# A change to a kernel

A Trainium2 kernel in raw Bass. Each change is traced through the code before it is run; then its result is given, and at the end why.

## The inputs

From the reference program:

~~~python
kernel_name = 'mk_macaron_d2_jaxref_r8_a08d59'
~~~

The reference program's inputs, by name, type and shape:

~~~text
L0_attn_x: float32 [8, 256, 256]
L0_attn_W_in: float32 [1024, 256]
L0_attn_conv_w: float32 [512, 4]
L0_attn_conv_b: float32 [512]
L0_attn_Wx: float32 [160, 512]
L0_attn_dt_ln_w: float32 [128]
L0_attn_b_ln_w: float32 [16]
L0_attn_c_ln_w: float32 [16]
L0_attn_Wdt: float32 [512, 128]
L0_attn_dt_bias: float32 [512]
L0_attn_A: float32 [512, 16]
L0_attn_D: float32 [512]
L0_attn_Wout: float32 [256, 512]
L0_ffn_gate_w: float32 [16, 256]
L0_ffn_w13: float32 [16, 352, 256]
L0_ffn_w2: float32 [16, 256, 176]
L0_ffn_sw13: float32 [704, 256]
L0_ffn_sw2: float32 [256, 352]
L1_attn_Wq: float32 [256, 256]
L1_attn_bq: float32 [256]
L1_attn_Wk: float32 [256, 256]
L1_attn_bk: float32 [256]
L1_attn_Wv: float32 [256, 256]
L1_attn_bv: float32 [256]
L1_attn_Wo: float32 [256, 256]
L1_attn_bo: float32 [256]
L1_ffn_SU_ug: float32 [256]
L1_ffn_SU_dp: float32 [1024]
L1_ffn_Wscale_ug: float32 [2048]
L1_ffn_Wscale_dp: float32 [256]
L1_ffn_W_up: float32 [1024, 256]
L1_ffn_W_gate: float32 [1024, 256]
L1_ffn_W_down: float32 [256, 1024]
~~~

## The kernel

This version passes the check below. Parts that the changes do not touch are left out, as marked.

~~~python
from contextlib import ExitStack
import numpy as np
import concourse.bass as bass
from concourse import mybir
F32 = mybir.dt.float32
F32R = mybir.dt.float32r
ALU = mybir.AluOpType
ACT = mybir.ActivationFunctionType
AX_X = mybir.AxisListType.X
P = 128
BATCH, SEQ, HID = 8, 256, 256
TOK = BATCH * SEQ
TILES = TOK // P
CHUNK = 512
# ... lines 15 to 29 left out
class Sem:
    def __init__(self, k, name, per=0, credit=0, passes=0, total=0):
        self.per, self.key = per, k.kind + name
        key = self.key
        if key in k.used:
            self.sem, self.base = k.used[key]
        else:
            self.sem, self.base = k.ctx.enter_context(k.nc.semaphore(key)), credit
            if credit:
                k.credits.append(self)
        k.used[key] = self.sem, self.base + (total or passes * per)
    def at(self, count, it=0):
        v = it * self.per + (count + self.base)
        assert not isinstance(v, int) or v > 0, (self.key, count, it)
        return v
class Kern:
    def __init__(self, nc, ctx):
        self.nc, self.ctx, self.kind, self.credits, self.used = nc, ctx, "", [], {}
        self.base = 20480
        self.psum = ctx.enter_context(nc.psum_tensor("psum", [P, 8, 512], F32))
        self.X = self.keep("X", [P, TILES, HID])
# ... lines 51 to 61 left out
        self.nm = self.keep("mean_rstd", [P, 2, 2])
        self.half = self.keep("minus_half", [P, 16])
        self.gw = self.keep("gate_w_raw", [P, KB, NEXP])
        self.gwp = self.keep("gate_w_parts", [P, KB, 2 * NEXP], F32R)
        self.lgT = self.keep("logitsT_parts", [2 * NEXP, CHUNK])
        self.fold = self.keep("add_parts", [2 * NEXP, NEXP])
        self.lg = self.keep("logits", [P, TILES, NEXP])
        self.ex = self.keep("exps", [P, TILES, NEXP])
        self.mx = self.keep("top8", [P, TILES, 8])
        self.rest = self.keep("not_chosen", [P, TILES, NEXP])
        self.red = self.keep("row_stats", [P, TILES])
# ... lines 73 to 79 left out
    def at(self, name, shape, dt, off):
        return self.nc.alloc_sbuf_tensor_at(name, list(shape), dt, offset=off)
    def keep(self, name, shape, dt=F32):
        t = self.at(name, shape, dt, self.base)
        self.base += -(-4 * int(np.prod(shape[1:])) // 32) * 32
        return t
# ... lines 86 to 96 left out
    at = tile * P
# ... lines 98 to 114 left out
class Tail:
# ... lines 116 to 171 left out
    def bank(self, p=1):
# ... lines 173 to 189 left out
    def pe(self, e, c, slot):
        k, p = self.k, slot // 2
        if slot in (0, 2) and self.back:
            if slot == 0:
                e.wait_ge(self.src_ready.sem, self.src_ready.at(1, c))
            elif not self.two:
# ... lines 196 to 219 left out
    def act(self, e, c, slot):
        k, p = self.k, slot // 2
        if slot in (0, 2) and c < self.by_act:
            e.wait_ge(self.s_rs.sem, self.s_rs.at(p + 1, c))
            for j in range(2):
                m = e.activation(k.xst[:, p, j, :], k.X[:, c * 4 + 2 * p + j, :], ACT.Identity,
                                 bias=k.nm[:, p, j:j + 1], scale=k.rs[:, p, j:j + 1])
            m.then_inc(self.s_xs.sem, 1)
        if slot in (1, 3) and not self.last:
            e.wait_ge(self.s_fw.sem, self.s_fw.at(p + 1, c))
            e.activation(k.xH[:, :, bass.ds(c * CHUNK + p * 256, 256)],
                         self.bank(p).rearrange("p (k t) -> p k t", k=KB), ACT.Copy).then_inc(self.s_xH.sem, 1)
# ... lines 232 to 242 left out
        for kb in range(KB):
# ... lines 244 to 261 left out
    def keep_logits(self, e, c, bank):
        e.wait_ge(self.r_lgT.sem, self.r_lgT.at(1, c))
        e.activation(self.k.lgT[:], bank[0:2 * NEXP, :], ACT.Copy).then_inc(self.r_lgTs.sem, 1)
# ... lines 265 to 268 left out
    def gates_hi(self, e, c, bank):
        e.wait_ge(self.r_cT.sem, self.r_cT.at(1, c))
        e.activation(self.k.gate[:, bass.ds(c * CHUNK, CHUNK)], bank[0:NEXP, :], ACT.Copy).then_inc(self.r_cH.sem, 1)
    def choose(self, e, c, bank, part=None):
        k, t = self.k, 4 * self.n
        n = [(0, 2, 3 + 2 * t)[part or 0]]
# ... lines 275 to 277 left out
        def step(ins, wait=True):
# ... lines 279 to 282 left out
        if part in (None, 0):
            over = red.unsqueeze(2).broadcast_to([P, t, NEXP])
            e.wait_ge(self.r_lg.sem, self.r_lg.at(1, c))
            logits = bank[:, 0:t * NEXP].rearrange("p (j x) -> p j x", j=t)
            step(e.tensor_reduce(red, logits, AX_X, ALU.max))
            step(e.tensor_tensor(lg, logits, over, ALU.subtract), wait=(part is None))
        if part == 0:
            return
        if part in (None, 1):
# ... lines 292 to 298 left out
            for j in range(t):
                if j == 0:
                    k.own(e)
                step(e.match_replace(rest[:, j, :], mx[:, j, :], ex[:, j, :], 0.0), wait=(part is None and j == t - 1))
        if part == 1:
# ... lines 304 to 306 left out
        step(e.tensor_reduce(all6, lg, AX_X, ALU.add))
        step(e.tensor_scalar(all6, all6, 1e-20, None, ALU.add))
        step(e.reciprocal(inv, all6))
        step(e.tensor_tensor(lg, lg, inv.unsqueeze(2).broadcast_to([P, t, NEXP]), ALU.mult))
        assert n[0] == self.r_v.per, n[0]
    def store_gates(self, e, table, chunks=range(NCH)):
        for c in chunks:
            cols = slice(c * CHUNK, (c + 1) * CHUNK)
            e.wait_ge(self.r_cH.sem, self.r_cH.at(1, c))
            e.dma_start(table[:, cols], self.k.gate[:, cols]).then_inc(self.r_gd[c].sem, 16)
        for c in chunks:
            e.wait_ge(self.r_gd[c].sem, self.r_gd[c].at(16))
    def sync(self, e):
# ... lines 320 to 323 left out
        for p in range(2):
            e.wait_ge(self.s_add.sem, self.s_add.at(p + 1, NCH - 1))
            rows = slice((TILES - 4 + 2 * p) * P, (TILES - 2 + 2 * p) * P)
# ... lines 327 to 329 left out
    def pool(self, e, c, slot):
        if slot in (0, 2) and not self.last:
# ... lines 332 to 336 left out
            if c < self.by_act:
                e.tensor_tensor(k.rs[:, p, :], k.rs[:, p, :], k.half[:, 0:2], ALU.pow).then_inc(self.s_pw.sem, 1)
                e.wait_ge(self.s_pw.sem, self.s_pw.at(2 * p + 1, c))
                e.tensor_tensor(k.nm[:, p, :], k.mv[:, p, :, 0], k.rs[:, p, :], ALU.mult).then_inc(self.s_pw.sem, 1)
                e.wait_ge(self.s_pw.sem, self.s_pw.at(2 * p + 2, c))
                e.tensor_scalar(k.nm[:, p, :], k.nm[:, p, :], -1.0, None, ALU.mult).then_inc(self.s_rs.sem, 1)
# ... lines 343 to 375 left out
    def low(self, e, c, p):
# ... lines 377 to 380 left out
        cols = bass.ds(c * CHUNK + p * 256, 256)
        e.tensor_tensor(k.xL[:, :, cols], self.bank(p).rearrange("p (k t) -> p k t", k=KB),
                        k.xH[:, :, cols].bitcast(F32), ALU.subtract).then_inc(self.s_xL.sem, 1)
    def both(self, e, c, p):
        k, cols = self.k, bass.ds(c * CHUNK + p * 256, 256)
        e.wait_ge(self.s_fw.sem, self.s_fw.at(p + 1, c))
        e.tensor_copy(k.xH[:, :, cols], self.bank(p).rearrange("p (k t) -> p k t", k=KB)).then_inc(self.s_xH.sem, 1)
# ... lines 388 to 398 left out
class Glu:
    WCOLS = 2 * KB * P + HID
    PIECES = 5
# ... lines 402 to 412 left out
    def __init__(self, k, tag, sizes, pack, gates, before, tail, handed=False):
# ... lines 414 to 419 left out
        self.before, self.tail = before, tail
        k.kind = "glu_"
        self.steps = [(g, c, t) for g, n in enumerate(sizes) for c in range(NCH) for t in range(n)]
        self.index = {at: j for j, at in enumerate(self.steps)}
        self.N = N = len(self.steps)
# ... lines 425 to 471 left out
    def used(self, n):
        for g, size in enumerate(self.sizes):
# ... lines 474 to 501 left out
    def piece(self, e, j):
# ... lines 503 to 506 left out
        at, cols = i % self.PIECES, slice(c * CHUNK, (c + 1) * CHUNK)
# ... lines 508 to 513 left out
        for lo, hi, x in cuts:
            row = ones if x is None else table[x, cols]
            e.dma_start(self.gp[lo:hi, at, :], row.partition_broadcast(hi - lo)).then_inc(self.s_gp[at].sem, 16)
    def sync(self, e, meanwhile=None):
        if self.guest:
            self.clear(e)
        elif self.prev:
# ... lines 521 to 543 left out
    def gu(self, e, j):
# ... lines 545 to 552 left out
        cols = slice(c * CHUNK, (c + 1) * CHUNK)
        for half in range(2):
            for kb in range(KB):
                w = slice((half * KB + kb) * P, (half * KB + kb + 1) * P)
                m = three(e, k.psum[:, b + half, :], self.wH[slot][:, w], self.wL[slot][:, w],
                          k.xH[:, kb, cols], k.xL[:, kb, cols], kb == 0, kb == KB - 1)
            m.then_inc((self.s_gu if half else self.s_gs).sem, 1)
    def down(self, e, j):
# ... lines 561 to 564 left out
        w, slot, end = slice(2 * KB * P, 2 * KB * P + HID), self.tile(j) % self.G, t == self.sizes[g] - 1
        for n in range(4):
            rows = slice(n * P, (n + 1) * P)
# ... lines 568 to 613 left out
    def split_hi(self, e, n):
# ... lines 615 to 620 left out
        e.activation(self.wH[t][:], self.raw[:, r, :], ACT.Copy).then_inc(self.s_wH.sem, 1)
# ... lines 622 to 632 left out
    def scalar(self, e):
# ... lines 634 to 636 left out
        for j in range(self.N):
# ... lines 638 to 648 left out
            e.activation(self.hH[:, b, :], self.hb[:, b, :], ACT.Copy).then_inc(self.s_hH.sem, 1)
# ... lines 650 to 656 left out
            elif self.hands and j == self.N - 2:
# ... lines 658 to 660 left out
        elif not (self.hands or self.lends):
            self.tail.final(self.tail.act, e, self.next and self.next.lead_act)
    def take(self, e, n):
# ... lines 664 to 669 left out
        for p in range(2):
            if by_half and p == 0:
                e.wait_ge(self.s_half.sem, self.s_half.at(1))
            elif by_half:
# ... lines 674 to 680 left out
    def vector(self, e):
# ... lines 682 to 685 left out
        for j in range(self.N):
# ... lines 687 to 728 left out
            elif self.hands and j == self.N - 2:
# ... lines 730 to 733 left out
        elif not (self.hands or self.lends):
            self.tail.final(self.tail.dve, e, self.next and self.next.lead_dve)
class Entry:
# ... lines 737 to 753 left out
    def pe(self, e, j):
        t, ps = self.tail, self.k.psum
# ... lines 756 to 760 left out
        if j in self.LOGITS:
# ... lines 762 to 765 left out
            elif c:
# ... lines 767 to 779 left out
        t, ps = self.tail, self.k.psum
# ... lines 781 to 815 left out
    def dve_late(self, e, j):
# ... lines 817 to 822 left out
        for part in range(3):
            if j - part in self.TURN:
                c = self.TURN[j - part]
                t.choose(e, c, self.bank(c), part)
# ... lines 827 to 833 left out
class Reentry(Entry):
# ... lines 835 to 837 left out
    def pe(self, e, j):
# ... lines 839 to 841 left out
        elif j + 2 < self.PAIRS:
# ... lines 843 to 851 left out
class Scan:
    UNITS = 2 * NST
    N = NCH * UNITS
# ... lines 855 to 868 left out
    def __init__(self, k, tag, ins, before, tail, table):
        self.k, self.ins, self.before, self.tail, self.table = k, ins, before, tail, table
        k.kind = tag
        self.s_load, self.s_wh, self.s_wl = Sem(k, "load"), Sem(k, "wh"), Sem(k, "wl")
        self.s_one, self.s_zero, self.s_diag = Sem(k, "one"), Sem(k, "zero"), Sem(k, "diag")
# ... lines 874 to 877 left out
        self.s_ms, self.s_ln, self.s_rt, self.s_nm = Sem(k, "ms"), Sem(k, "ln"), Sem(k, "rt"), Sem(k, "nm")
# ... lines 879 to 890 left out
        for q in range(self.N):
            it = self.job(q)
# ... lines 893 to 898 left out
        self.sq = [new(f"squares{i}", [n, CHUNK]) for i, n in enumerate(self.NORM)]
        self.wt = [new(f"weighted{i}", [n, CHUNK]) for i, n in enumerate(self.NORM)]
# ... lines 901 to 910 left out
        at = a.off
# ... lines 912 to 916 left out
        self.hp = new("conv_in", [P, 2, 2, SEQ + KCONV - 1])
# ... lines 918 to 939 left out
    def job(self, q):
        c, r = divmod(q, self.UNITS)
        name, ahead, *half = self.JOBS.get(r, (None, 0))
        if c == NCH - 1 and r in self.LAST:
            name, ahead, *half = self.LAST[r]
        if c == 0 and r in self.START:
            name, ahead, *half = self.START[r]
        part = half[0] if half else None
        return (name, c + ahead, part) if name and 0 <= c + ahead < NCH else None
# ... lines 949 to 984 left out
    def early(self, e):
        e.wait_ge(self.s_load.sem, 16 * self.LOADS)
        w, step = self.raw.shape[1] // 4, self.PACE
        for n in range(4):
            if n % 2 == 0:
                e.wait_ge(self.prev.s_hL.sem, self.prev.s_hL.at(step + 1))
                step += 1
            e.tensor_copy(self.wH[:, n * w:(n + 1) * w], self.raw[:, n * w:(n + 1) * w]).then_inc(self.s_wh.sem, 1)
        e.wait_ge(self.s_wh.sem, self.s_wh.at(4))
        for n in range(4):
            if n % 2 == 0:
                e.wait_ge(self.prev.s_hL.sem, self.prev.s_hL.at(step + 1))
                step += 1
            e.tensor_tensor(self.wL[:, n * w:(n + 1) * w], self.raw[:, n * w:(n + 1) * w],
                            self.wH[:, n * w:(n + 1) * w].bitcast(F32), ALU.subtract).then_inc(self.s_wl.sem, 1)
        e.memset(self.mean[0][:], 1.0 / RANK).then_inc(self.s_one.sem, 1)
        e.memset(self.eps[:], EPS).then_inc(self.s_one.sem, 1)
        e.memset(self.hp[:, :, :, 0:KCONV - 1], 0.0).then_inc(self.s_one.sem, 1)
        for m in range(IB):
            e.wait_ge(self.prev.s_hL.sem, self.prev.s_hL.at(step + 1))
            step += 1
            for tap in range(KCONV):
                e.tensor_scalar(self.taps[:, m, tap, :], self.k.ident[:], self.cw[:, m, tap:tap + 1], None,
                                ALU.mult).then_inc(self.s_diag.sem, 1)
        for m in range(IB):
            e.tensor_scalar(self.Dd[:, m, :], self.k.ident[:], self.D[:, m:m + 1], None,
                            ALU.mult).then_inc(self.s_diag.sem, 1)
    def pool(self, e):
        def inputs(q):
# ... lines 1014 to 1021 left out
            e.tensor_tensor(self.st[q % self.NBUF][:], self.dtu[:, 2 * h:2 * h + 2, :],
                            self.Bs[:, q % self.RING, :].unsqueeze(1).broadcast_to([P, 2, CHUNK]),
# ... lines 1024 to 1059 left out
    def lost(self, e, c, h):
        b, m = 2 * c + h, slice(2 * h, 2 * h + 2)
# ... lines 1062 to 1064 left out
    def step(self, e, c, h):
        b, m = 2 * c + h, slice(2 * h, 2 * h + 2)
# ... lines 1067 to 1069 left out
    def times_u(self, e, c, h):
        b, m = 2 * c + h, slice(2 * h, 2 * h + 2)
# ... lines 1072 to 1080 left out
    def first_steps(self, e):
        m = slice(0, 2)
# ... lines 1083 to 1092 left out
    def vacant(self, e, prior):
# ... lines 1094 to 1099 left out
        elif name[0] == "h":
            e.wait_ge(self.s_hp.sem, self.s_hp.at(4 * c + i + 1))
        elif name[0] == "v":
            e.wait_ge(self.s_u.sem, self.s_u.at(4 * c + i + 1))
        elif name[0] == "g":
            e.wait_ge(self.s_sg.sem, self.s_sg.at(4 * c + i + 1))
        elif name[0:2] == "xp":
            e.wait_ge(self.s_xw.sem, self.s_xw.at(2 * c + i + 1))
        elif name[0:2] == "ms":
            e.wait_ge(self.s_ln.sem, self.s_ln.at(2 * c + i + 1))
        elif name[0:2] == "dt":
            e.wait_ge(self.s_relu.sem, self.s_relu.at(4 * c + i + 1))
        elif name[0:3] == "out":
            e.wait_ge(self.tail.s_add.sem, self.tail.s_add.at(i + 1, c))
        elif name[0:2] == "ln":
            e.wait_ge(self.tail.s_xL.sem, self.tail.s_xL.at(i + 1, c))
    def tensor(self, e):
        k, ps = self.k, self.k.psum
        def project(c, m, bank):
            cols = slice(c * CHUNK, (c + 1) * CHUNK)
            self.before.ready(e, c)
            for kb in range(KB):
                w = slice(kb * 2 * IN + m * P, kb * 2 * IN + (m + 1) * P)
                x = three(e, ps[:, bank, :], self.wH[:, w], self.wL[:, w], k.xH[:, kb, cols], k.xL[:, kb, cols],
                          kb == 0, kb == KB - 1)
            return x
        def conv(c, m, bank, part):
            e.wait_ge(self.s_hp.sem, self.s_hp.at(4 * c + m + 1))
            for tap in range(2 * part, 2 * part + 2):
                x = e.matmul(ps[:, bank, :].rearrange("p (s t) -> p s t", s=2), self.taps[:, m, tap, :],
                             self.hp[:, m % 2, :, tap:tap + SEQ], start=(tap == 0), stop=(tap == KCONV - 1))
            if part:
                x.then_inc(self.s_cv.sem, 1)
        def x_proj(c, i, bank, part):
            a, n = ((0, RANK), (RANK, 2 * NST))[i]
            for ib in range(2 * part, 2 * part + 2):
# ... lines 1136 to 1138 left out
            if part:
# ... lines 1140 to 1148 left out
        def output(c, p, bank, part):
            e.wait_ge(self.s_yg.sem, self.s_yg.at(2 * c + 2))
            for j in range(2) if part is None else (part,):
                rows = slice((2 * p + j) * P, (2 * p + j + 1) * P)
# ... lines 1153 to 1156 left out
        def job(it, bank):
            name, c, part = it
            if part != 1:
                self.vacant(e, self.prior[name, c])
            i = int(name[-1])
            if name[0] == "h":
                project(c, i, bank).then_inc(self.s_hin.sem, 1)
            elif name[0] == "g":
                project(c, IB + i, bank).then_inc(self.s_gin.sem, 1)
            elif name[0] == "v":
                conv(c, i, bank, part)
            elif name[0:2] == "xp":
                x_proj(c, i, bank, part)
            elif name[0:2] == "ms":
                mean(c, i, bank)
            elif name[0:2] == "dt":
                times(c, i, bank)
            elif name[0:3] == "out":
                output(c, i, bank, part)
            else:
                self.tail.home = ps[:, bank, :]
                self.tail.pe(e, c, 2 * i + 1)
                self.tail.home = None
        def begin():
# ... lines 1181 to 1186 left out
            for ib in range(IB):
                e.wait_ge(self.s_u.sem, self.s_u.at(ib + 1))
                for i, (a, n) in enumerate(((0, RANK), (RANK, 2 * NST))):
# ... lines 1190 to 1202 left out
            e.matmul(ps[:, self.BANK, :], self.pick[:, 0:1].broadcast_to([P, P]), self.bc[:, 0, :], start=True,
                     stop=True).then_inc(self.s_b0.sem, 1)
            e.wait_ge(self.s_relu.sem, self.s_relu.at(2))
        def spread(q):
# ... lines 1207 to 1210 left out
            e.matmul(ps[:, 6, :], self.pick[:, x:x + 1].broadcast_to([P, P]), self.bc[:, c % 2, :], start=True,
# ... lines 1212 to 1214 left out
        for q in range(self.N):
# ... lines 1216 to 1227 left out
            if self.job(q):
                job(self.job(q), self.BANK)
# ... lines 1230 to 1234 left out
        for i, bank in enumerate(self.ENDS):
            job((f"out{i}", NCH - 1, None), bank)
        if not self.next:
            self.tail.final(self.tail.pe, e)
    def scalar(self, e):
        k, ps = self.k, self.k.psum
# ... lines 1241 to 1243 left out
        def first_tap(i):
            e.wait_ge(self.s_hp.sem, self.s_hp.at(i + 1))
            e.activation(self.u(0, i).rearrange("p (s t) -> p s t", s=2), self.hp[:, i % 2, :, 0:SEQ], ACT.Copy,
                         scale=self.cw[:, i, 0:1]).then_inc(self.s_tap0.sem, 1)
        def weighted(c, i, bank):
            e.activation(self.wt[i][:], ps[0:self.NORM[i], bank, :], ACT.Copy,
                         scale=self.lnw[i][:]).then_inc(self.s_xw.sem, 1)
        def take(it, bank):
# ... lines 1252 to 1256 left out
            if name[0] == "h":
# ... lines 1258 to 1260 left out
                e.activation(self.hp[:, i % 2, :, KCONV - 1:], ps[:, bank, :].rearrange("p (s t) -> p s t", s=2),
                             ACT.Copy).then_inc(self.s_hp.sem, 1)
            elif name[0] == "v":
# ... lines 1264 to 1272 left out
            elif name[0] == "g":
# ... lines 1274 to 1278 left out
            elif name[0:2] == "xp":
# ... lines 1280 to 1289 left out
            elif name[0:2] == "ms":
# ... lines 1291 to 1295 left out
            elif name[0:2] == "dt":
# ... lines 1297 to 1304 left out
            elif name[0:2] == "ln":
# ... lines 1306 to 1308 left out
        def log(c, h):
# ... lines 1310 to 1313 left out
            e.activation(self.t[:], self.ax[:], ACT.Copy, bias=1.0).then_inc(self.s_w.sem, 1)
# ... lines 1315 to 1318 left out
            if b:
                e.wait_ge(self.s_l.sem, self.s_l.at(b + 1))
                e.activation(self.t[:], self.t[:], ACT.Copy, bias=-1.0).then_inc(self.s_w1.sem, 1)
# ... lines 1322 to 1335 left out
        def rows_hi(c):
# ... lines 1337 to 1339 left out
            e.activation(self.bc[0:2 * NST, c % 2, :], self.wt[1][:], ACT.Copy).then_inc(self.s_bH.sem, 1)
        e.wait_ge(self.s_one.sem, self.s_one.at(3))
        self.prev.freed(e)
        for it, bank in ((("h0", 0), 0), (("h1", 0), 1), (("v0", 0), None), (("h2", 0), 2), (("v1", 0), None),
                         (("h3", 0), 3), (("v2", 0), None), (("v3", 0), None)):
# ... lines 1345 to 1358 left out
        for q in range(self.N):
# ... lines 1360 to 1362 left out
            if q and self.job(q - 1):
                take(self.job(q - 1), self.BANK)
# ... lines 1365 to 1376 left out
    def vector(self, e):
        k, ps = self.k, self.k.psum
        def convolve(i):
# ... lines 1380 to 1382 left out
            for tap in range(1, KCONV):
                x, w = self.hp[:, i % 2, :, tap:tap + SEQ], self.cw[:, i, tap:tap + 1]
# ... lines 1385 to 1394 left out
        def weigh(q):
# ... lines 1396 to 1398 left out
            e.tensor_tensor(st[:], st[:], ps[:, 6, :].unsqueeze(1).broadcast_to([P, 2, CHUNK]), ALU.mult).then_inc(self.s_z.sem, 1)
        def gate(c, h):
            b, m = 2 * c + h, slice(2 * h, 2 * h + 2)
# ... lines 1402 to 1406 left out
        def add(c, p, bank=self.BANK):
# ... lines 1408 to 1418 left out
        for b in range(2):
            e.tensor_copy(self.bc[64:P, b, :], self.eye[64:P, 0:1].broadcast_to([64, CHUNK]))
# ... lines 1421 to 1437 left out
        e.tensor_tensor(self.st[0][:], self.dtu[:, 0:2, :], ps[:, self.BANK, :].unsqueeze(1).broadcast_to([P, 2, CHUNK]),
# ... lines 1439 to 1458 left out
class Attention:
    UNITS = 8
    N = NCH * UNITS
# ... lines 1462 to 1466 left out
    def __init__(self, k, tag, ins, before, tail, rows, fixed):
        self.k, self.ins, self.before, self.tail = k, ins, before, tail
        self.rows, self.fixed = rows, fixed
        k.kind = tag
        self.s_load, self.s_wh, self.s_wl = Sem(k, "load"), Sem(k, "wh"), Sem(k, "wl")
        self.s_fix, self.s_kept, self.s_fill = Sem(k, "fix"), Sem(k, "kept"), Sem(k, "fill")
        self.s_one, self.s_bo = Sem(k, "one"), Sem(k, "bo")
        self.s_in, self.s_hi, self.s_lo = Sem(k, "in"), Sem(k, "hi"), Sem(k, "lo")
# ... lines 1475 to 1484 stand in the diff
        for c in range(NCH):
            for u in range(self.UNITS):
                for slot in range(2):
                    job = self.job(c, u, slot)
                    if job and job[0][0:2] != "ln":
                        self.prior[job], last = last, job
# ... lines 1491 to 1493 left out
        self.pt = new("pT", [P, 2, 3, CHUNK])
        self.p0, self.p1 = new("p0", [P, 3, 4, P]), new("p1", [P, 3, 4, SEQ])
# ... lines 1496 to 1508 left out
        self.mask, self.one = new("mask", [P, P], F32R), new("ident_r", [P, P], F32R)
# ... lines 1510 to 1512 left out
        self.nm = new("neg_max", [P, 3, 8])
# ... lines 1514 to 1522 left out
    def job(self, c, u, slot):
        name, ahead = self.JOBS.get((u, slot), (None, 0))
        if not name or name == "v1" and c == 0 or name == "out1" and c == 0 or c + ahead >= NCH:
            return None
        return name, c + ahead
# ... lines 1528 to 1531 left out
    def head(self, y, g):
        half, x = y // 2, 2 * g + y % 2
        return slice(64 * half, 64 * half + self.ROWS), x
    def weight(self, which, kb):
        at = (which * KB + kb) * HID
        return self.wH[:, at:at + HID], self.wL[:, at:at + HID]
    def read(self, e):
        e.wait_ge(self.s_pv.sem, self.s_pv.at(self.N))
# ... lines 1540 to 1543 left out
    def guest(self, part, e, c, slot):
        tail, c = self.norm_of(c)
        tail.home = self.k.psum[:, self.NORM, :]
        {"pe": tail.pe, "both": tail.both}[part](e, c, slot)
        tail.home = None
    def load(self, e):
        i = self.ins
        for n, w in enumerate(("Wq", "Wk", "Wv", "Wo")):
            e.dma_start(self.raw[:, n * KB * HID:(n + 1) * KB * HID], i[w]).then_inc(self.s_load.sem, 16)
        for dst, name in ((self.mraw, "mask"), (self.bq, "bq"), (self.bk, "bk"), (self.bv, "bv"), (self.fix[0], "fixed")):
            e.dma_start(dst[:], i[name]).then_inc(self.s_load.sem, 16)
        e.dma_start(self.bo[:], i["bo"].partition_broadcast(P)).then_inc(self.s_load.sem, 16)
    def sync(self, e):
# ... lines 1557 to 1564 left out
        for kb in range(KB):
            for half in range(2):
                r = 64 * half + 3 * HD
                e.dma_start(self.st[0][r:r + 2, kb, :, :].bitcast(F32),
                            self.fixed[0][32:34, :].unsqueeze(1).broadcast_to([2, 4, CHUNK])
# ... lines 1570 to 1574 left out
        for c in range(NCH):
            for kb in range(KB):
                n = KB * c + kb
                for i in range(2):
                    e.wait_ge(self.s_lo.sem, self.s_lo.at(2 * n + i + 1))
                    for part, tile in enumerate((self.stH, self.stL)):
                        e.dma_start(self.rows[part, i, c, kb * P:(kb + 1) * P, :],
                                    tile[:, i, :].bitcast(F32)).then_inc(self.s_row[i].sem, 16)
# ... lines 1583 to 1589 stand in the diff
                            at = 64 * half + r
                            e.dma_start(self.st[i][at:at + HD, kb, :, :].bitcast(F32), src[half]).then_inc(self.s_stack[i][kb].sem, 16)
        if self.tail.last:
            self.tail.sync(e)
    def pool(self, e):
        def bias(c):
            e.wait_ge(self.before.s_xs.sem, self.before.s_xs.at(2, c))
            x = self.k.X[:, 4 * c:4 * c + 4, :]
            e.tensor_tensor(x, x, self.bo[:].unsqueeze(1).broadcast_to([P, 4, HID]), ALU.add).then_inc(self.s_bo.sem, 1)
        def divide(n):
            e.wait_ge(self.s_rec.sem, self.s_rec.at(n + 1))
            r = n % 3
            for at, p, w in ((0, self.p0[:, r, :, :], P), (4, self.p1[:, r, :, :], SEQ)):
                m = e.tensor_tensor(p, p, self.rec[:, r, at:at + 4].unsqueeze(2).broadcast_to([P, 4, w]), ALU.mult)
# ... lines 1604 to 1619 left out
    def vacant(self, e, job):
        name, c = self.prior[job]
# ... lines 1622 to 1624 left out
        elif name in ("v0", "v1"):
# ... lines 1626 to 1631 left out
    def project(self, e, name, c, bank):
        k, which, kb = self.k, "qk".index(name[0]), int(name[1])
        cols = slice(c * CHUNK, (c + 1) * CHUNK)
        self.before.ready(e, c)
        for b in range(KB):
            wH, wL = (w[:, kb * P:(kb + 1) * P] for w in self.weight(which, b))
            m = three(e, k.psum[:, bank, :], wH, wL, k.xH[:, b, cols], k.xL[:, b, cols], b == 0, b == KB - 1)
# ... lines 1639 to 1647 left out
    def tensor(self, e):
        k, ps = self.k, self.k.psum
        def values(c, p, bank):
            self.before.ready(e, c)
            for j in range(2):
                cols = slice(c * CHUNK + (2 * p + j) * P, c * CHUNK + (2 * p + j + 1) * P)
                for b in range(KB):
                    m = three(e, ps[:, bank, j * HID:(j + 1) * HID], k.xH[:, b, cols], k.xL[:, b, cols],
                              *self.weight(2, b), j == 0 and b == 0, j == 1 and b == KB - 1)
            m.then_inc(self.s_vp.sem, 1)
        def output(c, p):
            e.wait_ge(self.s_oL.sem, self.s_oL.at(4 * c + p + 3))
            for j in range(2):
                cols = slice((2 * p + j) * P, (2 * p + j + 1) * P)
                for b in range(KB):
                    m = three(e, ps[:, self.BANK, j * HID:(j + 1) * HID], self.oH[:, b, cols], self.oL[:, b, cols],
                              *self.weight(3, b), j == 0 and b == 0, j == 1 and b == KB - 1)
            m.then_inc(self.s_out.sem, 1)
        def job(c, u, slot):
            it = self.job(c, u, slot)
            if not it:
                return
            self.vacant(e, it)
            name, c = it
            n = int(name[-1])
            if name[0] in "qk":
                self.project(e, name, c, self.BANK)
            elif name[0] == "v":
                values(c, n, self.BANK)
            else:
                output(c, n)
# ... lines 1679 to 1699 stand in the diff
                                kk[r, kb, x, b * SEQ:(b + 1) * SEQ], start=(y % 2 == 0), stop=False)
# ... lines 1701 to 1732 stand in the diff
                    elif x % 2:
                        block = self.p1[:, n % 3, 2 * t + x // 2, 0:P]
                    else:
                        block = self.p0[:, n % 3, 2 * t + x // 2, :]
                    m = e.transpose(ps[:, 3 + t, x * P:(x + 1) * P], block, k.ident[:])
                m.then_inc(self.s_T.sem, 1)
        def weigh(n):
            c, kb, b, g = self.unit(n)
            e.wait_ge(self.s_v.sem, self.s_v.at(2 * c + b + 1))
            if n > 1 and g == 0:
                e.wait_ge(self.s_oL.sem, self.s_oL.at(n // 2))
# ... lines 1744 to 1752 stand in the diff
                        m = e.matmul(ps[at:at + 32, 6, 0:SEQ], v, self.pt[:, n % 2, x // 2, x % 2 * SEQ:(x % 2 + 1) * SEQ],
                                     start=(g == 0), stop=False)
                    else:
                        m = e.matmul(ps[at:at + 32, 6, P:SEQ], v, self.pt[:, n % 2, 2, x * P:(x + 1) * P],
# ... lines 1757 to 1783 stand in the diff
        self.vacant(e, ("out1", c))
        output(c, 1)
    def beside_act(self, e, j):
        W = KB * HID
        if j == 12:
            e.wait_ge(self.s_load.sem, self.s_load.at(16 * self.LOADS))
            e.activation(self.wH[:, 0:W], self.raw[:, 0:W], ACT.Copy, scale=HD ** -0.5)
        if j == 13:
            e.activation(self.wH[:, W:], self.raw[:, W:], ACT.Copy).then_inc(self.s_wh.sem, 1)
# ... lines 1793 to 1796 left out
    def beside_dve(self, e, j):
        W = KB * HID
        if j == 13:
            e.wait_ge(self.s_load.sem, self.s_load.at(16 * self.LOADS))
            e.tensor_scalar(self.bqs[:], self.bq[:], HD ** -0.5, None, ALU.mult)
            e.tensor_copy(self.mask[:], self.mraw[:])
            e.tensor_copy(self.one[:], self.k.ident[:])
# ... lines 1804 to 1818 left out
        n, i, kb = self.block(name, c), "qk".index(name[0]), int(name[1])
# ... lines 1820 to 1826 left out
        n, i, kb = self.block(name, c), "qk".index(name[0]), int(name[1])
# ... lines 1828 to 1831 left out
    def scalar(self, e):
        k, ps = self.k, self.k.psum
        def values_out(c, p, bank):
            e.wait_ge(self.s_vp.sem, self.s_vp.at(2 * c + p + 1))
            if c:
                e.wait_ge(self.s_pv.sem, self.s_pv.at(8 * c - 2 + 2 * p))
# ... lines 1838 to 1840 left out
            e.activation(v, ps[:, bank, :].rearrange("p (a z d) -> p a z d", z=2, d=HD), ACT.Copy).then_inc(self.s_v.sem, 1)
        def out_hi(m):
            c, kb, b, _ = self.unit(2 * m + 1)
            e.wait_ge(self.s_pv.sem, self.s_pv.at(2 * m + 2))
            if c:
                e.wait_ge(self.s_out.sem, self.s_out.at(2 * c - 1 + b))
            e.activation(self.oH[:, kb, b * SEQ:(b + 1) * SEQ], ps[:, 6, 0:SEQ], ACT.Identity,
                         bias=self.bv[:, kb:kb + 1]).then_inc(self.s_oH.sem, 1)
        def job(c, u, slot):
            it = self.job(c, u, slot)
            if not it:
                return
            name, c = it
            n = int(name[-1])
            if name[0] in "qk":
                self.rows_hi(e, name, c, self.BANK)
            elif name[0] == "v":
                values_out(c, n, self.BANK)
        def exps(n, part):
            if part == 0:
                e.wait_ge(self.s_nA.sem, self.s_nA.at(n + 1))
                if n >= 3:
                    e.wait_ge(self.s_T.sem, self.s_T.at(3 * n - 6))
                    e.wait_ge(self.s_rec.sem, self.s_rec.at(n - 2))
                for x in range(4):
                    m = e.activation(self.p0[:, n % 3, x, :], ps[:, 0, x * P:(x + 1) * P], ACT.Exp,
# ... lines 1867 to 1882 stand in the diff
        self.rows_hi(e, "q1", 0, 3)
        self.rows_hi(e, "k1", 0, 4)
        exps(1, 0)
        exps(1, 1)
        values_out(0, 0, 5)
        values_out(0, 1, self.BANK)
        for n in range(self.N):
            c, u = divmod(n, self.UNITS)
            if n + 2 < self.N:
                exps(n + 2, 0)
# ... lines 1893 to 1906 stand in the diff
        k, ps = self.k, self.k.psum
        def out_lo(m):
            c, kb, b, _ = self.unit(2 * m + 1)
            e.wait_ge(self.s_oH.sem, self.s_oH.at(m + 1))
            at = slice(b * SEQ, (b + 1) * SEQ)
            e.scalar_tensor_tensor(self.oL[:, kb, at], ps[:, 6, 0:SEQ], self.bv[:, kb:kb + 1],
# ... lines 1913 to 1918 left out
        def job(c, u, slot):
            it = self.job(c, u, slot)
            if not it:
                return
            name, c = it
            n = int(name[-1])
            if name[0] in "qk":
                self.rows_lo(e, name, c, self.BANK)
            elif name[0:3] == "out":
                add(c, n)
            elif name[0:2] == "ln":
                self.guest("both", e, c, n)
        def first(n):
            e.wait_ge(self.s_SA.sem, self.s_SA.at(n + 1))
# ... lines 1933 to 1951 stand in the diff
                tail.stats(e, tc, u // 4)
            if u in (1, 5):
                tail.norm(e, tc, u // 4)
        first(0)
        second(0)
# ... lines 1957 to 1961 left out
        for n in range(self.N):
            c, u = divmod(n, self.UNITS)
            if n + 1 < self.N:
                recip(n + 1)
            if n + 2 < self.N:
                first(n + 2)
            if n + 2 < self.N:
# ... lines 1969 to 1975 stand in the diff
            if n == self.N - 2:
                self.next.early_lo(e, 0)
        self.next.early_lo(e, 1)
        out_lo(self.N // 2 - 1)
        add(NCH - 1, 1)
class Prep:
# ... lines 1982 to 2024 left out
    def tensor(self, e, n):
        if n == 0:
            e.wait_ge(self.s_load.sem, 16 * 7)
        elif n <= self.NB:
# ... lines 2029 to 2039 left out
    def scalar(self, e, n):
        e.wait_ge(self.s_mm.sem, self.s_mm.at(n + 1))
        if n < self.NB:
            if n >= 2:
                e.wait_ge(self.s_bf.sem, self.s_bf.at(2 * n - 2))
            e.activation(self.t1[:, n % 2, :], self.k.psum[:, 7, :], ACT.Copy).then_inc(self.s_ev.sem, 1)
            return
        for b in range(2):
            at = 4 * (n - self.NB) + 2 * b
            m = e.activation(self.d[0][:, at:at + 2, :].rearrange("p a f -> p (a f)"),
                             self.k.psum[:, self.BANKS[b], :], ACT.Copy)
        m.then_inc(self.s_ev.sem, 1)
    def sums(self, e, n):
# ... lines 2053 to 2062 left out
        for kb, op in enumerate((ALU.add, ALU.subtract)):
# ... lines 2064 to 2066 left out
        for kb in range(KB):
# ... lines 2068 to 2071 left out
    def pool(self, e):
        step = self.PACE
        e.wait_ge(self.s_ev.sem, self.s_ev.at(self.NB + 2))
        for stage, h in enumerate((1, 2, 4)):
# ... lines 2076 to 2080 left out
            for to, op in enumerate((ALU.add, ALU.subtract)):
                e.wait_ge(self.moe.s_hL.sem, self.moe.s_hL.at(step + 1))
                step += 1
                for x in range(2):
                    rows, cols = (slice(x * n, (x + 1) * n), slice(0, f)) if h < 4 else (slice(0, 1), slice(x * f, (x + 1) * f))
                    e.tensor_tensor(b[:, rows, to, cols], a[:, rows, 0, cols], a[:, rows, 1, cols],
# ... lines 2087 to 2095 left out
        for t in range(0, FFN_TILES, 2):
# ... lines 2097 to 2099 left out
            e.tensor_tensor(self.d[1][:, t:t + 2, :], self.d[1][:, t:t + 2, :],
                            self.cd[:].unsqueeze(1).broadcast_to([P, 2, HID]), ALU.mult).then_inc(self.s_d.sem, 1)
def program(nc, ins, out, stages=6):
    with ExitStack() as ctx:
# ... lines 2104 to 2109 left out
        rows = nc.dram_tensor("attn_rows", [2, 2, NCH, HID, CHUNK], F32, kind="Internal").ap()
# ... lines 2111 to 2161 left out
        def _(e):
# ... lines 2163 to 2166 left out
            parts[1].early(e)
# ... lines 2168 to 2190 left out
def layout(inputs):
# ... lines 2192 to 2233 left out
    fixed[:HEADS] = np.tile(-slopes[:, None] * (SEQ - 1 - np.arange(SEQ, dtype=f32))[None, :], (1, 2))
    fixed[32:] = 1.0
    out["fixed"] = fixed
    out["mask"] = np.where(np.arange(P)[None, :] > np.arange(P)[:, None], MASKED, 0.0).astype(f32)
# ... lines 2238 to 2248 left out
def kernel(**inputs):
# ... lines 2250 to 2255 left out
    out = nc.dram_tensor("out", [BATCH, SEQ, HID], F32, kind="ExternalOutput").ap()
    program(nc, ins, out)
    return run_bass_kernel_spmd(nc, [arrays], core_ids=[0]).results[0]["out"]
~~~

## The check

Each version is built for the chip and then run in the instruction-level simulator with its race detector on. The run must end, and the outputs must be finite and agree with the reference within bounds. A version can fail by a data race, a semaphore race, a deadlock, NaN or inf, wrong values, a read of memory that it has not written, or a refusal by the build. The simulator fills memory that was never written with NaN and refuses most reads of bytes that still belong to an earlier tile.

## Change 1, to the kernel above

~~~diff
--- before.py
+++ after.py
@@ -1475,10 +1475,10 @@
         self.s_row = [Sem(k, f"row{i}") for i in range(2)]
         self.s_stack = [[Sem(k, f"stack{i}_{kb}") for kb in range(KB)] for i in range(2)]
         self.s_SA, self.s_S, self.s_nA, self.s_nB = Sem(k, "SA"), Sem(k, "S"), Sem(k, "nA"), Sem(k, "nB")
-        self.s_left = Sem(k, "left")
+        self.s_right = Sem(k, "right")
         self.s_eA, self.s_exp, self.s_rec = Sem(k, "eA"), Sem(k, "exp"), Sem(k, "rec")
         self.s_p, self.s_T = Sem(k, "p"), Sem(k, "T")
-        self.s_pt01, self.s_pt2, self.s_pv = Sem(k, "pt01"), Sem(k, "pt2"), Sem(k, "pv")
+        self.s_pt, self.s_pv = [Sem(k, f"pt{t}") for t in range(3)], Sem(k, "pv")
         self.s_vp, self.s_v = Sem(k, "vp"), Sem(k, "v")
         self.s_oH, self.s_oL, self.s_out = Sem(k, "oH"), Sem(k, "oL"), Sem(k, "out")
         self.prior, last = {}, ("v1", 0)
@@ -1583,7 +1583,7 @@
                 for i in range(2):
                     e.wait_ge(self.s_row[i].sem, self.s_row[i].at(32 * (n + 1)))
                     if c and i == 0:
-                        e.wait_ge(self.s_S.sem, self.s_S.at(8 * (c - 1) + 4 * kb + 4))
+                        e.wait_ge(self.s_S.sem, self.s_S.at(16 * (c - 1) + 8 * kb + 8))
                     for part, r in zip(((0, 1, 0), (0, 0, 1))[i], (0, HD, 2 * HD)):
                         src = self.rows[part, i, c, kb * P:(kb + 1) * P, :].rearrange("(m h d) t -> h d m t", h=2, d=HD)
                         for half in range(2):
@@ -1679,21 +1679,16 @@
         def norm(c, u, n):
             it = self.job(c, u, 0)
             if it:
-                e.wait_ge(self.s_pt2.sem, self.s_pt2.at(n))
+                e.wait_ge(self.s_pt[2].sem, self.s_pt[2].at(n))
                 self.guest("pe", e, it[1], 2 * int(it[0][-1]) + 1)
             return it
-        def scores(n):
+        def scores(n, part):
             c, kb, b, g = self.unit(n)
-            if n % 4 == 0:
-                for i in range(2):
-                    e.wait_ge(self.s_stack[i][kb].sem, self.s_stack[i][kb].at(96 * (c + 1)))
-            if n:
-                e.wait_ge(self.s_eA.sem, self.s_eA.at(n))
             q, kk = self.st
             def early(y):
                 r, x = self.head(y, g)
                 return e.matmul(ps[:, 0, y * P:(y + 1) * P], q[r, kb, x, b * SEQ:b * SEQ + P],
-                                kk[r, kb, x, b * SEQ:b * SEQ + P], start=False, stop=(y == 3))
+                                kk[r, kb, x, b * SEQ:b * SEQ + P], start=False, stop=(y == 1))
             def late(y):
                 r, x = self.head(y, g)
                 return e.matmul(ps[:, 1 + y // 2, y % 2 * SEQ:(y % 2 + 1) * SEQ], q[r, kb, x, b * SEQ + P:(b + 1) * SEQ],
@@ -1701,32 +1696,37 @@
             def masked():
                 e.matmul(ps[:, 0, :].rearrange("p (x t) -> p x t", x=4), self.one[:],
                          self.mask[:].unsqueeze(1).broadcast_to([P, 4, P]), start=True, stop=False)
-            masked()
-            if n:
-                e.wait_ge(self.s_exp.sem, self.s_exp.at(n))
-            early(0)
-            late(2)
-            early(1).then_inc(self.s_left.sem, 1)
-            late(3)
-            late(0)
-            e.wait_ge(self.s_left.sem, self.s_left.at(n + 1))
-            early(2)
-            late(1)
-            early(3).then_inc(self.s_SA.sem, 1)
-            for y in range(2):
-                m = e.matmul(ps[:, 1 + y, :].rearrange("p (x t) -> p x t", x=2)[:, :, P:], self.one[:],
-                             self.mask[:].unsqueeze(1).broadcast_to([P, 2, P]), start=False, stop=True)
-            m.then_inc(self.s_S.sem, 1)
+            if part == 0:
+                if n % 4 == 0:
+                    for i in range(2):
+                        e.wait_ge(self.s_stack[i][kb].sem, self.s_stack[i][kb].at(96 * (c + 1)))
+                if n:
+                    e.wait_ge(self.s_eA.sem, self.s_eA.at(n))
+                masked()
+                if n:
+                    e.wait_ge(self.s_exp.sem, self.s_exp.at(2 * n - 1))
+                early(2)
+                late(0)
+                early(3).then_inc(self.s_right.sem, 1)
+                late(1)
+            else:
+                e.wait_ge(self.s_right.sem, self.s_right.at(n + 1))
+                if n:
+                    e.wait_ge(self.s_exp.sem, self.s_exp.at(2 * n))
+                early(0)
+                late(2)
+                early(1).then_inc(self.s_SA.sem, 1)
+                late(3)
+            e.matmul(ps[:, 1 + part, :].rearrange("p (x t) -> p x t", x=2)[:, :, P:], self.one[:],
+                     self.mask[:].unsqueeze(1).broadcast_to([P, 2, P]), start=False, stop=True).then_inc(self.s_S.sem, 1)
         def turn(n, groups, norm):
             e.wait_ge(self.s_p.sem, self.s_p.at(n + 1))
             if norm and 2 in groups:
                 tail, tc = self.norm_of(norm[1])
                 e.wait_ge(tail.s_xL.sem, tail.s_xL.at(int(norm[0][-1]) + 1, tc))
             for t in groups:
-                if n and t < 2:
-                    e.wait_ge(self.s_pt01.sem, self.s_pt01.at(2 * n - 1 + t))
-                elif n:
-                    e.wait_ge(self.s_pt2.sem, self.s_pt2.at(n))
+                if n:
+                    e.wait_ge(self.s_pt[t].sem, self.s_pt[t].at(n))
                 for x in range(4):
                     if t == 2:
                         block = self.p1[:, n % 3, x, P:]
@@ -1744,9 +1744,9 @@
             for t in range(2):
                 for x in range(4):
                     if t == 0 and x % 2 == 0:
-                        e.wait_ge(self.s_pt01.sem, self.s_pt01.at(2 * n + x // 2 + 1))
+                        e.wait_ge(self.s_pt[x // 2].sem, self.s_pt[x // 2].at(n + 1))
                     elif x == 0:
-                        e.wait_ge(self.s_pt2.sem, self.s_pt2.at(n + 1))
+                        e.wait_ge(self.s_pt[2].sem, self.s_pt[2].at(n + 1))
                     v = self.v[:, 2 * b + t, 4 * kb + x, g * HD:(g + 2) * HD]
                     at = 32 * x
                     if t == 0:
@@ -1757,27 +1757,32 @@
                                      start=False, stop=(g == 1))
             m.then_inc(self.s_pv.sem, 1)
         e.wait_ge(self.s_fill.sem, self.s_fill.at(16 * 6 * KB))
-        scores(0)
+        for part in range(2):
+            scores(0, part)
         self.project(e, "q1", 0, 3)
         self.project(e, "k1", 0, 4)
-        scores(1)
+        for part in range(2):
+            scores(1, part)
         self.prev.taken(e, NCH - 1)
         values(0, 0, 5)
         values(0, 1, self.BANK)
+        scores(2, 0)
         for n in range(self.N):
             c, u = divmod(n, self.UNITS)
             if n + 2 < self.N:
-                scores(n + 2)
+                scores(n + 2, 1)
             guest = norm(c, u, n)
             if n == 0:
                 e.wait_ge(self.s_lo.sem, self.s_lo.at(4))
                 e.wait_ge(self.s_v.sem, self.s_v.at(1))
             turn(n, (0, 1) if guest else (0, 1, 2), guest)
+            job(c, u, 1)
             if n:
                 weigh(n - 1)
-            job(c, u, 1)
             if guest:
                 turn(n, (2,), guest)
+            if n + 3 < self.N:
+                scores(n + 3, 0)
         weigh(self.N - 1)
         self.next.gu(e, 0)
         c = NCH - 1
@@ -1867,16 +1872,18 @@
                                      bias=self.nm[:, n % 3, x:x + 1], accum_out=self.sum[:, n % 3, x:x + 1])
                 m.then_inc(self.s_eA.sem, 1)
                 return
-            e.wait_ge(self.s_nB.sem, self.s_nB.at(n + 1))
             for x in range(4):
+                if x % 2 == 0:
+                    e.wait_ge(self.s_nB.sem, self.s_nB.at(2 * n + x // 2 + 1))
                 m = e.activation(self.p1[:, n % 3, x, :], ps[:, 1 + x // 2, x % 2 * SEQ:(x % 2 + 1) * SEQ], ACT.Exp,
                                  bias=self.nm[:, n % 3, 4 + x:5 + x], accum_out=self.sum[:, n % 3, 4 + x:5 + x])
-            m.then_inc(self.s_exp.sem, 1)
-        def keep(n, t):
-            e.wait_ge(self.s_T.sem, self.s_T.at(3 * n + t + 1))
+                if x % 2:
+                    m.then_inc(self.s_exp.sem, 1)
+        def keep(n):
+            e.wait_ge(self.s_T.sem, self.s_T.at(3 * n + 1))
             if n > 1:
                 e.wait_ge(self.s_pv.sem, self.s_pv.at(n - 1))
-            e.activation(self.pt[:, n % 2, t, :], ps[:, 3 + t, :], ACT.Copy).then_inc(self.s_pt01.sem, 1)
+            e.activation(self.pt[:, n % 2, 0, :], ps[:, 3, :], ACT.Copy).then_inc(self.s_pt[0].sem, 1)
         self.prev.freed(e)
         exps(0, 0)
         exps(0, 1)
@@ -1893,14 +1900,12 @@
                 exps(n + 2, 1)
             if n == self.N - 2:
                 self.next.early_hi(e, 0)
-                keep(n, 0)
-                keep(n, 1)
+                keep(n)
             if n and n % 2 == 0:
                 out_hi(n // 2 - 1)
             job(c, u, 1)
             if n != self.N - 2:
-                keep(n, 0)
-                keep(n, 1)
+                keep(n)
         self.next.early_hi(e, 1)
         out_hi(self.N // 2 - 1)
     def vector(self, e):
@@ -1933,19 +1938,20 @@
             e.tensor_reduce(self.nm[:, n % 3, 0:4], ps[:, 0, :].rearrange("p (x t) -> p x t", x=4), AX_X,
                             ALU.max, negate=True).then_inc(self.s_nA.sem, 1)
         def second(n):
-            e.wait_ge(self.s_S.sem, self.s_S.at(n + 1))
-            e.tensor_reduce(self.nm[:, n % 3, 4:8], ps[:, 1:3, :].rearrange("p b (x t) -> p (b x) t", x=2), AX_X,
-                            ALU.max, negate=True).then_inc(self.s_nB.sem, 1)
+            for i in range(2):
+                e.wait_ge(self.s_S.sem, self.s_S.at(2 * n + i + 1))
+                e.tensor_reduce(self.nm[:, n % 3, 4 + 2 * i:6 + 2 * i], ps[:, 1 + i, :].rearrange("p (x t) -> p x t", x=2),
+                                AX_X, ALU.max, negate=True).then_inc(self.s_nB.sem, 1)
         def recip(n):
-            e.wait_ge(self.s_exp.sem, self.s_exp.at(n + 1))
+            e.wait_ge(self.s_exp.sem, self.s_exp.at(2 * n + 2))
             if n >= 3:
                 e.wait_ge(self.s_p.sem, self.s_p.at(n - 2))
             e.reciprocal(self.rec[:, n % 3, :], self.sum[:, n % 3, :]).then_inc(self.s_rec.sem, 1)
-        def keep(n):
-            e.wait_ge(self.s_T.sem, self.s_T.at(3 * n + 3))
+        def keep(n, t):
+            e.wait_ge(self.s_T.sem, self.s_T.at(3 * n + t + 1))
             if n > 1:
                 e.wait_ge(self.s_pv.sem, self.s_pv.at(n - 1))
-            e.tensor_copy(self.pt[:, n % 2, 2, :], ps[:, 5, :]).then_inc(self.s_pt2.sem, 1)
+            e.tensor_copy(self.pt[:, n % 2, t, :], ps[:, 3 + t, :]).then_inc(self.s_pt[t].sem, 1)
         def norm(c, u):
             tail, tc = self.norm_of(c - 1)
             if u in (0, 4):
@@ -1969,7 +1975,8 @@
                 second(n + 2)
             norm(c, u)
             job(c, u, 0)
-            keep(n)
+            keep(n, 1)
+            keep(n, 2)
             if n and n % 2 == 0:
                 out_lo(n // 2 - 1)
             job(c, u, 1)
~~~

### Trace

1. Hunks in order.
 - Constructor: `s_left` becomes `s_right`; `s_pt01` and `s_pt2` become the list `s_pt`.
 - SP: the `s_S` wait goes from 8/4/4 to 16/8/8.
 - `norm`: now waits on `s_pt[2]`.
 - `scores(n, part)`: split. Part 0 fills bank 0's heads 2,3 and bank 1; part 1 fills bank 0's heads 0,1 and bank 2. Each increments `s_S`.
 - `turn`, `weigh`: waits on `s_pt[t]`.
 - `tensor`: `scores(2, 0)` joins the preamble, `scores(n + 3, 0)` ends the loop body, and `job` moves ahead of `weigh(n - 1)`.
 - ACT: `exps` part 1 increments `s_exp` twice; `keep(n)` copies bank 3 only.
 - DVE: `second` becomes two reduces; `recip` waits for 2n+2; `keep(n, t)` copies banks 4 and 5.

2. Names. `s_pt` is built from `Sem(k, f"pt{t}")` for t 0..2, one semaphore more than before, and `s_right` replaces `s_left` one for one. All printed uses of the old names are replaced. The total semaphore count cannot be formed from the printed lines.

3. Do row tiles collide in bank 0? `head` gives y 0,1 rows from 0 and y 2,3 rows from 64. Part 0 issues early(2) (rows 64, bank 0), late(0) (rows 0, bank 1), early(3) (rows 64, bank 0), late(1) (rows 0, bank 1). Part 1 first does `e.wait_ge(self.s_right.sem, self.s_right.at(n + 1))`, then early(0) (rows 0, bank 0), late(2) (rows 64, bank 2), early(1), late(3). The Trainium skill's PSUM page says different row tiles may not access one bank at once. The only change of row tile inside bank 0 within a unit is early(3) to early(0), and the wait covers it; from early(1) to the next unit's early(2) the `s_eA` wait stands between. Bank 1 sees only rows 0 and bank 2 only rows 64, each followed by the full-height mask matmul, which shares rows with them. `masked()` is full height before early(2). This closes.

4. Accumulation flags. `masked()` has `start=True` on all of bank 0 and every early has `start=False`. Printed work between the two parts goes to banks 3 to 6, `BANK` and `NORM`. In the preamble, `project` uses 3 and 4 and `values` uses 5 and `BANK`; `scores(2, 0)` then stays open until `scores(2, 1)`. The late flags are not printed in full and are unaltered; late(0) precedes late(1) and late(2) precedes late(3) as before. The masks on columns P: still come after both.

5. Are banks 0, 1 and 2 free before being rewritten? Unit n part 0 waits eA(n) for bank 0; that count comes from `exps(n-1, 0)`, after `first(n-1)`. For bank 1 it waits exp(2n-1): unit n-1 gives 2(n-1)+1 after x=1, so both ACT reads are done, and ACT itself waited nB(2(n-1)+1), so the DVE read is done. Part 1 waits exp(2n), after x=3, for bank 2. At n=1 these are 1 and 2, at n=16 they are 31 and 32, at n=31 they are 61 and 62.

6. Readers. `second(n)` waits S(2n+1) for bank 1 and S(2n+2) for bank 2. The order of `scores` calls is (0,0),(0,1),(1,0),(1,1),(2,0),(2,1),(3,0)..., so odd counts are part 0. The skill's TensorE page says matmuls complete in program order. `first(n)` waits SA(n+1) from early(1); early 2 and 3 had finished by the `s_right` wait. The nm slices are 4+2i:6+2i, and exps x=0 and x=2 wait 2n+1 and 2n+2. `recip` waits exp(2n+2), so all eight sums are written.

7. SP's wait. Chunk 1, kb 0 gets 8, the end of units 0..3; kb 1 gets 16, the end of units 4..7; chunk 3, kb 1 gets 48, the end of unit 23. The second increment of each unit follows all four earlies and lates of it. The stack is therefore not overwritten while read.

8. The pT tile. `turn` group t at n waits pt[t](n), which is the copy of unit n-1 out of bank 3+t. DVE `keep(n, t)` waits T(3n+t+1) and, for n>1, pv(n-1), so `weigh(n-2)` has left slot n%2. `weigh(n)` reads x//2 = 0, 1 after pt[0], pt[1] at n+1, then slot 2 after pt[2]. VectorE may read PSUM, and both writers fill the same fp32 tile. `norm` waits pt[2](n) as before.

9. Can the early part 0 deadlock? At the end of PE iteration n, `scores(n + 3, 0)` needs eA(n+3) and exp(2n+5), from ACT's `exps(n + 2, ...)` in iteration n. That needs `first` and `second` of n+2 on DVE, fed by `scores(n + 2, 1)` at the top of PE iteration n. ACT and DVE reach these calls after iteration n-1's keeps, which `turn(n-1)` feeds. In the preamble, `scores(2, 0)` needs exps(1,1), printed on ACT ahead of its loop; the DVE lines 1957 to 1961 that would call `second(1)` are left out, but `scores(2)` at the loop's start needed the same event before.

10. The stack wait moves earlier: `scores(8, 0)` sits at the end of iteration 5 instead of the start of 6. The old order already required the q0 and k0 jobs of the next chunk by iteration 5, and job 5 precedes this call. `rows_lo` of iteration 5 depends on turn(5) and weigh(3), both issued. No cycle shows.

11. Can `job` before `weigh(n - 1)` deadlock? `output(c, p)` waits oL(4c+p+3). For out0 that is `out_lo(4c+2)`, at DVE iteration 8c+6, needing pv(8c+6), made by `weigh(8c+5)` in PE iteration 8c+6. So out0 at u=6 would hang, and u=7 is safe. out1 of chunk c-1 needs `weigh(8c-1)` in iteration 8c, so u=0 would hang and from u=1 on that weigh is already issued. JOBS stands in omitted lines.

12. Other jobs under the move. v1 at its earliest, u=0, has ACT waiting pv(8c); PE issues the projection, then `weigh(8c-1)` in the same iteration, so ACT proceeds. v0 waits pv(8c-2), and ACT's `keep` after `job` rules out placing it before u=6 already in the passing code; the next PE job then follows that weigh. The guest's group 2 still comes after `job` and `weigh`, and DVE's `keep(n, 2)` precedes no event they need. `weigh(8c+6)` in iteration 8c+7 already waits oL(4c+3), so out0 at u=7 costs nothing more. Nothing printed shows a hang.

13. Tail. `weigh(self.N - 1)` waits pt[0], pt[1], pt[2] at N, which lie behind p(N), rec(N) and exp(2N), so banks 0 to 5 are drained before `self.next.gu(e, 0)`.

14. Weighing. No race, flag or count fault follows from the printed lines. The riskiest new access is early(0) into bank 0 after early(3) from the other row tile, closed by the `s_right` wait. The remaining doubt is where JOBS places the out jobs, which could give a hang. The forecast is a pass.

Verdict before the run: it passes the check (chance of passing: 81 in 100).

### Result

The version passed the check. It also gave the right result on a Trainium2 chip.

## Why change 1 passed

A near version failed with a data race:

~~~text
PsumBankConflict: PSUM bank conflict (core 0): PE WRITE(psum) and the earlier DVE READ(psum) both use PSUM bank 0, partitions 0-31, and nothing orders them: the earlier instruction is DVE instruction #1523 and engine PE is only synchronized with DVE instructions through #1520.
Prior Instruction I-6586 : DVE TensorReduce wait:S[attn_SA]>=1 out=[dt.float32@attn_neg_max_190_set+2:[[24, 128], [1, 2]]] in=[dt.float32@psum_set+256:[[4096, 128], [128, 2], [1, 128]]] op=AluOpType.max axis=AxisListType.X negate=True  update:S[attn_nA]++1
[cut]
~~~

From that version to this one (the hunks that bear on the fault; 4 others are left out):

~~~diff
--- before.py
+++ after.py
@@ -1476,4 +1476,5 @@
         self.s_stack = [[Sem(k, f"stack{i}_{kb}") for kb in range(KB)] for i in range(2)]
         self.s_SA, self.s_S, self.s_nA, self.s_nB = Sem(k, "SA"), Sem(k, "S"), Sem(k, "nA"), Sem(k, "nB")
+        self.s_right = Sem(k, "right")
         self.s_eA, self.s_exp, self.s_rec = Sem(k, "eA"), Sem(k, "exp"), Sem(k, "rec")
         self.s_p, self.s_T = Sem(k, "p"), Sem(k, "T")
@@ -1682,38 +1683,41 @@
                 self.guest("pe", e, it[1], 2 * int(it[0][-1]) + 1)
             return it
-        def scores(n):
+        def scores(n, part):
             c, kb, b, g = self.unit(n)
-            if n % 4 == 0:
-                for i in range(2):
-                    e.wait_ge(self.s_stack[i][kb].sem, self.s_stack[i][kb].at(96 * (c + 1)))
-            if n:
-                e.wait_ge(self.s_eA.sem, self.s_eA.at(n))
             q, kk = self.st
             def early(y):
                 r, x = self.head(y, g)
                 return e.matmul(ps[:, 0, y * P:(y + 1) * P], q[r, kb, x, b * SEQ:b * SEQ + P],
-                                kk[r, kb, x, b * SEQ:b * SEQ + P], start=False, stop=(y % 2 == 1))
+                                kk[r, kb, x, b * SEQ:b * SEQ + P], start=False, stop=(y == 1))
             def late(y):
                 r, x = self.head(y, g)
                 return e.matmul(ps[:, 1 + y // 2, y % 2 * SEQ:(y % 2 + 1) * SEQ], q[r, kb, x, b * SEQ + P:(b + 1) * SEQ],
                                 kk[r, kb, x, b * SEQ:(b + 1) * SEQ], start=(y % 2 == 0), stop=False)
-            def masked(bank, cols, start):
-                return e.matmul(ps[:, bank, :].rearrange("p (x t) -> p x t", t=P)[:, cols, :], self.one[:],
-                                self.mask[:].unsqueeze(1).broadcast_to([P, 2, P]), start=start, stop=not start)
-            masked(0, slice(2, 4), True)
-            if n:
-                e.wait_ge(self.s_exp.sem, self.s_exp.at(n))
-            early(2)
-            late(0)
-            early(3).then_inc(self.s_SA.sem, 1)
-            late(1)
-            masked(1, slice(1, 4, 2), False).then_inc(self.s_S.sem, 1)
-            e.wait_ge(self.s_SA.sem, self.s_SA.at(2 * n + 1))
-            masked(0, slice(0, 2), True)
-            early(0)
-            late(2)
-            early(1).then_inc(self.s_SA.sem, 1)
-            late(3)
-            masked(2, slice(1, 4, 2), False).then_inc(self.s_S.sem, 1)
+            def masked():
+                e.matmul(ps[:, 0, :].rearrange("p (x t) -> p x t", x=4), self.one[:],
+                         self.mask[:].unsqueeze(1).broadcast_to([P, 4, P]), start=True, stop=False)
+            if part == 0:
+                if n % 4 == 0:
+                    for i in range(2):
+                        e.wait_ge(self.s_stack[i][kb].sem, self.s_stack[i][kb].at(96 * (c + 1)))
+                if n:
+                    e.wait_ge(self.s_eA.sem, self.s_eA.at(n))
+                masked()
+                if n:
+                    e.wait_ge(self.s_exp.sem, self.s_exp.at(2 * n - 1))
+                early(2)
+                late(0)
+                early(3).then_inc(self.s_right.sem, 1)
+                late(1)
+            else:
+                e.wait_ge(self.s_right.sem, self.s_right.at(n + 1))
+                if n:
+                    e.wait_ge(self.s_exp.sem, self.s_exp.at(2 * n))
+                early(0)
+                late(2)
+                early(1).then_inc(self.s_SA.sem, 1)
+                late(3)
+            e.matmul(ps[:, 1 + part, :].rearrange("p (x t) -> p x t", x=2)[:, :, P:], self.one[:],
+                     self.mask[:].unsqueeze(1).broadcast_to([P, 2, P]), start=False, stop=True).then_inc(self.s_S.sem, 1)
         def turn(n, groups, norm):
             e.wait_ge(self.s_p.sem, self.s_p.at(n + 1))
@@ -1855,10 +1864,9 @@
         def exps(n, part):
             if part == 0:
+                e.wait_ge(self.s_nA.sem, self.s_nA.at(n + 1))
                 if n >= 3:
                     e.wait_ge(self.s_T.sem, self.s_T.at(3 * n - 6))
                     e.wait_ge(self.s_rec.sem, self.s_rec.at(n - 2))
-                for x in (2, 3, 0, 1):
-                    if x % 2 == 0:
-                        e.wait_ge(self.s_nA.sem, self.s_nA.at(2 * n + (1 if x else 2)))
+                for x in range(4):
                     m = e.activation(self.p0[:, n % 3, x, :], ps[:, 0, x * P:(x + 1) * P], ACT.Exp,
                                      bias=self.nm[:, n % 3, x:x + 1], accum_out=self.sum[:, n % 3, x:x + 1])
@@ -1926,8 +1935,7 @@
                 self.guest("both", e, c, n)
         def first(n):
-            for i, x in enumerate((2, 0)):
-                e.wait_ge(self.s_SA.sem, self.s_SA.at(2 * n + i + 1))
-                e.tensor_reduce(self.nm[:, n % 3, x:x + 2], ps[:, 0, x * P:(x + 2) * P].rearrange("p (x t) -> p x t", x=2),
-                                AX_X, ALU.max, negate=True).then_inc(self.s_nA.sem, 1)
+            e.wait_ge(self.s_SA.sem, self.s_SA.at(n + 1))
+            e.tensor_reduce(self.nm[:, n % 3, 0:4], ps[:, 0, :].rearrange("p (x t) -> p x t", x=4), AX_X,
+                            ALU.max, negate=True).then_inc(self.s_nA.sem, 1)
         def second(n):
             for i in range(2):
~~~

The place most likely to break is bank 0, which DVE's `first` reads while PE fills it in two halves. Here `first(n)` issues one reduce over the whole bank after `e.wait_ge(self.s_SA.sem, self.s_SA.at(n + 1))`, and `s_SA` is raised only by `early(1)`, the last write to bank 0 in a unit. PE's next write there, `masked()` of the following unit, waits `self.s_eA.at(n)`, which ACT raises after waiting `s_nA`, so after the reduce. The switch of row tile inside the bank, `early(3)` to `early(0)`, is held by `self.s_right.at(n + 1)`, a semaphore that no DVE read waits on.

The near version let `early(3).then_inc(self.s_SA.sem, 1)` release the DVE reduce of heads 2 and 3, then had PE run `masked(0, slice(0, 2), True)` and `early(0)` in the same bank after waiting only on its own `s_SA`. The message shows that reduce (`wait:S[attn_SA]>=1`, input at `psum_set+256`) against an unordered PE write to bank 0, partitions 0-31. The PE instruction is not named; likely it is that `masked` call. The rule is in the message and the PSUM page: order accesses by bank and quadrant, not by column.

The trace in hindsight. The forecast was right. Steps 3, 5 and 6 decide it: the `s_right` wait between row tiles, `eA` and `exp` before each rewrite, and `early(1)` alone raising `s_SA`. Recounted, the waits hold: exp 1 and 2 at n=1, 61 and 62 at n=31; `s_S` 8, 16 and 48. Step 4 is wrong in two details that do not change its conclusion: the `late` flags are printed in full (`start=(y % 2 == 0), stop=False`), and no PE work stands between the two parts of a unit, since `scores(n + 3, 0)` ends one loop body and `scores(n + 2, 1)` opens the next. Step 9 rested on left-out DVE lines for `second(1)`, steps 11 and 12 on the unprinted `JOBS`, and step 2 on an unformed semaphore total; the pass settles these doubts for this build, and the chip run gave the right result. Step 14 named the row-tile access; the near version's fault was the neighbouring DVE read of a half-filled bank, which step 6 closes in passing.

To carry over. When one PSUM bank is filled in two parts, check that no other engine's read is released by the first part's semaphore while the second part still writes the same quadrant of that bank, even in other columns.
